# A change to a kernel

A Trainium2 kernel in raw Bass. Each change is traced through the code before it is run; then its result is given, and at the end why.

## The inputs

From the reference program:

~~~python
kernel_name = 'mk_prb_d1_jaxref_r4_607e33'
_drawn_inputs = setup_inputs
def setup_inputs(seed: int=0):
    np.random.seed(seed)
    _w = jnp.asarray
    def _L0_attn_setup():
        import jax, jax.numpy as jnp
        import numpy as np
        EMBED_DIM = 256
        NUM_HEADS = 16
        HEAD_DIM = EMBED_DIM // NUM_HEADS
        SCALING = HEAD_DIM ** (-0.5)
        key = jax.random.key(seed)
        k1, k2, k3, k4, k5 = jax.random.split(key, 5)
        B, S, E, H = (2, 512, EMBED_DIM, NUM_HEADS)
        x = jax.random.normal(k1, (B, S, E), dtype=jnp.float32)
        W_A = jax.random.normal(k2, (H, E), dtype=jnp.float32) * E ** (-0.5)
        W_V = jax.random.normal(k3, (E, E), dtype=jnp.float32) * E ** (-0.5)
        W_O = jax.random.normal(k4, (E, E), dtype=jnp.float32) * E ** (-0.5)
        b_O = jax.random.normal(k5, (E,), dtype=jnp.float32) * 0.01
        return {'x': x, 'W_A': W_A, 'W_V': W_V, 'W_O': W_O, 'b_O': b_O}
    _L0_attn_in = _L0_attn_setup()
    def _L0_ffn_setup():
        import jax, jax.numpy as jnp
        import numpy as np
        B, S, D, E, K = (4, 512, 256, 8, 2)
        H = 4 * D
        key = jax.random.key(seed)
        k0, k1, k2, k3 = jax.random.split(key, 4)
        x = jax.random.normal(k0, (B, S, D), dtype=jnp.float32)
        router_w = jax.random.normal(k1, (E, D), dtype=jnp.float32) * 0.02
        w1 = jax.random.normal(k2, (E, H, D), dtype=jnp.float32) * 0.02
        w2 = jax.random.normal(k3, (E, D, H), dtype=jnp.float32) * 0.02
        return {'x': x, 'router_w': router_w, 'w1': w1, 'w2': w2}
    _L0_ffn_in = _L0_ffn_setup()
    _d = {'L0_attn_x': _L0_attn_in['x'], 'L0_attn_W_A': _L0_attn_in['W_A'], 'L0_attn_W_V': _L0_attn_in['W_V'], 'L0_attn_W_O': _L0_attn_in['W_O'], 'L0_attn_b_O': _L0_attn_in['b_O'], 'L0_ffn_router_w': _L0_ffn_in['router_w'], 'L0_ffn_w1': _L0_ffn_in['w1'], 'L0_ffn_w2': _L0_ffn_in['w2']}
    _x0 = _d['L0_attn_x']
    _d['L0_attn_x'] = jax.random.normal(jax.random.fold_in(jax.random.key(seed), 1), (4, 1024, 256), dtype=_x0.dtype)
    del _x0
    return _d
def setup_inputs(seed=0):
    import zlib
    import numpy as np
    out = dict(_drawn_inputs(seed))
    spreads = {}
    factors = {'L0_attn_W_A': 2.862, 'L0_attn_b_O': 5.825}
    for name, (base, spread) in spreads.items():
        noise = np.random.default_rng([zlib.crc32(name.encode()), seed]).standard_normal(out[name].shape)
        drawn = base * np.exp(spread * noise) if base else spread * noise
        out[name] = jnp.asarray(drawn.astype(out[name].dtype))
    for name, factor in factors.items():
        out[name] = (out[name] * factor).astype(out[name].dtype)
    return out
~~~

## The kernel

This version passes the check below. Parts that the changes do not touch are left out, as marked.

~~~python
from contextlib import ExitStack
import concourse.bass as bass
from concourse import mybir
F32 = mybir.dt.float32
F16 = mybir.dt.float16
BF16 = mybir.dt.bfloat16
I32 = mybir.dt.int32
U32 = mybir.dt.uint32
ALU = mybir.AluOpType
ACT = mybir.ActivationFunctionType
AX = mybir.AxisListType
P = 128
B, S, D = 4, 1024, 256
NH, HD = 16, 16
NE, H = 8, 1024
TOK = B * S
NT = TOK // P
NJ = S // P
KD = D // P
KH = H // P
NP = 32
TS = 256
NTILE = (2 * TOK) // TS + NE - 1
NCOL = NTILE * TS // P
ROW = D + NE
PADROWS = 2 * P
NZ = S + P
HG = NH // NJ
NU = B * NJ
SH = 6
MAYBE = NU + NJ - SH
PC = 2
PIECE = 1024
NPIECE = NE * 4
PRE = 4
KB = 16
NBLK = 2 * NT // KB
NPAIR = NT // 2
BIG = 1e30
SCALE = float(HD) ** -0.5
EPS = 1e-5
C_ID, C_S, C_PAD, C_KEY, C_E = 0, P, P + NTILE, P + NTILE + NCOL, P + NTILE + NCOL + NE
C_F = C_E + NE
C_UT, C_ONE, C_NI = 0, P, 2 * P
C_B = 3 * P
C_TOK, C_IA, C_IR = 0, 2 * NT, 2 * NT + NCOL * KB
C_H = C_IR + P * KB
def build(nc, x, wlz, wvT, woT, b_o, w1T, w2T, const_f, const_b, const_h, zeros, out):
    x_g = x.rearrange("(b t p) d -> t p b d", p=P, t=NJ)
    x_cp = x.rearrange("(b a r) d -> b a (r d)", a=P, b=B)
    out_b = out[0:TOK, :].rearrange("(b a r) d -> b a (r d)", a=P, b=B)
    out_pair = out[0:TOK, :].rearrange("(g t p) d -> g p t d", p=P, t=2)
    w1_v = w1T.rearrange("e (k p) h -> e k p h", p=P)
    w2_v = w2T.rearrange("e (f c p) d -> e f p c d", p=P, f=2)
    with ExitStack() as ctx:
        xn_dram = nc.dram_tensor("xn_table", [TOK + PADROWS, ROW], F32).ap()
        z_dram = nc.dram_tensor("z_reversed", [B, NJ, HG, 2, NZ], BF16).ap()
        v_dram = nc.dram_tensor("v_halves", [P, 2 * NH * NJ * HD], BF16).ap()
        xn_g = xn_dram[0:TOK, :].rearrange("(b t p) d -> t p b d", p=P, t=NJ)
        xn_w8 = xn_dram[0:TOK, :].rearrange("(b t p) d -> p t b d", p=P, t=NJ)
        cursor = [16512]
        def sb(name, shape, dt, zone=None):
            size = 4 if dt in (F32, I32, U32) else 2
            for n in shape[1:]:
                size *= n
            c = cursor if zone is None else zone
            t = nc.alloc_sbuf_tensor_at(name, shape, dt, offset=c[0])
            c[0] += (size + 31) // 32 * 32
            return t
        w1_at = cursor[0]
        w1s = sb("w1s", [P, NE, 2, KD, H], BF16)
        w2_at = cursor[0]
        w2s = sb("w2s", [P, NE, KH, 2 * D], BF16)
        EXP = 2 * KD * H * 2
        xnT = sb("xnT", [P, NPAIR, 2 * D], F32, [w1_at + 4 * EXP])
        vtmp = sb("v_split3", [P, 2, NH, NJ, HD], BF16, [w1_at + 3 * EXP])
        ch = sb("const_h", [P, C_H], F16, [w1_at + 2 * EXP])
        xw = sb("x_normed", [P, NT, D], F32, [w2_at + 3 * EXP])
        zone = [w2_at + 3 * EXP]
        ohr = sb("onehot_r", [P, 2, P, KB], F16, zone)
        oha = sb("onehot_a", [P, 2, NCOL, KB], F16, zone)
        ohv = sb("onehot_v", [P, 2, NCOL, KB], F16, zone)
        ge = sb("tile_ge", [P, 2, NTILE, NE], F32, zone)
        idf = sb("list_f", [P, 2, NCOL], F32, zone)
        stage = [sb(f"w_stage{i}", [P, PIECE], F32, [w2_at + at * EXP + half * EXP // 2])
# ... lines 86 to 88 left out
        zone = [cursor[0]]
        vs = sb("v_split", [P, 3, 2, NH, NJ, HD], BF16)
        av = sb("attn_conv", [P, 3, 2, NH * HD, NJ // 2], F32, zone)
        assert zone[0] == cursor[0]
        zone = [cursor[0]]
        at = sb("attn_rows", [P, 4, D], F32, zone)
        y = sb("y", [P, 2, D], F32, zone)
        bo = sb("b_o", [P, D], F32, zone)
        xs = sb("x_sorted", [P, 2, 2, ROW], F32, zone)
        wo = sb("w_o", [P, KD, D], F32, zone)
        xT = sb("xT_split", [P, 2, KD, TS], BF16, zone)
        act = sb("gelu", [P, 2, 2 * TS], F32, zone)
        gh = sb("gelu_hi", [P, KH, TS], BF16, zone)
        gl_at = zone[0]
        gl = sb("gelu_lo", [P, KH, TS], BF16, zone)
        main_end = zone[0]
        zone = [cursor[0]]
# ... lines 106 to 109 left out
        t8 = sb("route_t8", [P, NT, NE], F32, zone)
# ... lines 111 to 123 left out
        zone = [gl_at]
# ... lines 125 to 145 left out
        tei = sb("tile_place", [P, NTILE + 1], I32)
        idt = sb("list", [P, NCOL], U32)
        g8 = sb("gate8", [P, 2, NE], F32)
        gate = sb("gate", [P, 2], F32)
        assert cursor[0] <= nc.sbuf_usable_end, (cursor[0], nc.sbuf_usable_end)
        bank = [ctx.enter_context(nc.psum_tensor(f"bank{i}", [P, 512], F32)) for i in range(4)]
        psz = ctx.enter_context(nc.psum_tensor("bank45", [P, 2, 512], F32))
        bank6 = ctx.enter_context(nc.psum_tensor("bank6", [P, 512], F32))
        bank7 = ctx.enter_context(nc.psum_tensor("bank7", [P, 512], F32))
        ps_t = (bank[0], bank[1], bank6, bank7)
        ps_lg = (bank[2], bank[3])
        ps_v = ps_t
        ps_cnt = bank[2][:, 0:2 * NE]
        ps_list = bank[2][:, P:P + NCOL]
        ps_h = [bank[0], bank[1], bank[2], bank[0]]
        ps_c = bank[3][:, 0:HG * P].rearrange("p (i c) -> p i c", c=HG * HD)
        ps_y = [psz[:, 0, 0:D], psz[:, 1, 0:D]]
        ps_x = bank6
        ps_ot, ps_o = bank7[:, 0:D], bank7[:, D:2 * D]
        ident = cf[:, C_ID:C_ID + P]
        def sems(text):
            return [ctx.enter_context(nc.semaphore(n)) for n in text.split()]
        cf_in, cb_in, ch_in, wcat_in, wv_in, wo_in, pads_out, x_out, xn_out, z_out, w8_out = sems(
            "cf_in cb_in ch_in wcat_in wv_in wo_in pads_out x_out xn_out z_out w8_out")
# ... lines 170 to 172 left out
        g_in = sems("g_in0 g_in1")
        v3_moved, acc_out = sems("v3_moved acc_out")
        consts_done, zpad_done, stats_done, aggr_done, std_done, rstd_done, coef_done, xn_done = sems(
            "consts_done zpad_done stats_done aggr_done std_done rstd_done coef_done xn_done")
# ... lines 177 to 179 left out
        ztp_done, zmax_done, zneg_done, zexp_done, zrec_done, zhi_done, zsplit_done = sems(
            "ztp_done zmax_done zneg_done zexp_done zrec_done zhi_done zsplit_done")
        route, rsub_done, route_exp, mask_done, gates_done, cnt_done, order_done = sems(
            "route rsub_done route_exp mask_done gates_done cnt_done order_done")
        cols_done, ohv_done, rows_done, listmm_done, list_done, tiles_done = sems(
            "cols_done ohv_done rows_done listmm_done list_done tiles_done")
        xtp_done, xhi_done, xlo_done, g1_done, gelu_done, glo_done, g2_done, y_done = sems(
            "xtp_done xhi_done xlo_done g1_done gelu_done glo_done g2_done y_done")
        g8_done, gate_done, conv_done, aoevac_done, aotp_done, aoT_done, wo_done, at_done = sems(
            "g8_done gate_done conv_done aoevac_done aotp_done aoT_done wo_done at_done")
        def evac_wait(eng, i):
            if i % 4 == 3:
                eng.wait_ge(evac_dve, i // 4 + 1)
            else:
                eng.wait_ge(evac_act, i - i // 4 + 1)
        def w_piece(place, q):
            if q < 2:
                return w1s[:, place, 0, q], w1s[:, place, 1, q], lambda s: s[:, :]
            half = w2s[:, place, (q - 2) * KH // 2:(q - 1) * KH // 2]
            return half[:, :, 0:D], half[:, :, D:2 * D], lambda s: s[:, :].rearrange("p (c d) -> p c d", d=D)
        def v_place(b):
            return vtmp if b == B - 1 else vs[:, b % (B - 1)]
        def acc_before(n):
            return 2 * n + min(max(n - 2, 0), NU) // 2
        def conv_at(n):
            if n < 4:
                return [PC + 2 * n, PC + 2 * n + 1]
            return [n + SH] if n + SH < NU else []
        def proj_at(n):
            if n < 4:
                return [0, 1] if n == 3 else []
            return [n - 2] if n - 2 < NU else []
        def for_tiles(eng, run):
            def units(n):
                run(n, [divmod(u, NJ) for u in conv_at(n)], [divmod(u, NJ) for u in proj_at(n)])
            for n in range(MAYBE):
                units(n)
            eng.wait_ge(tiles_done, 1)
            used = eng.value_load(tei[0:1, NTILE:NTILE + 1], min_val=2 * TOK // TS, max_val=NTILE)
            for n in range(MAYBE, NTILE):
                with eng.If(used > n):
                    units(n)
        block = ctx.enter_context(nc.Block())
        @block.sync
        def _(sp):
            def x_load(g):
                sp.dma_start(xw[:, B * g:B * (g + 1), :], x_g[g]).then_inc(x_in[g], 16)
            x_load(0)
            sp.dma_start(cf[:, :], const_f).then_inc(cf_in, 16)
            x_load(1)
            sp.dma_start(wcat[:, :, :], wlz.rearrange("(k p) n -> p k n", p=P)).then_inc(wcat_in, 16)
            for g in range(2, NJ):
                x_load(g)
            sp.dma_start(wv[:, :, :], wvT.rearrange("(k p) n -> p k n", p=P)).then_inc(wv_in, 16)
            sp.dma_start(cb[:, :], const_b).then_inc(cb_in, 16)
            sp.dma_start(ch[:, :], const_h).then_inc(ch_in, 16)
            for g in range(NJ):
                sp.wait_ge(xn_done, B * (g + 1))
                sp.dma_start(xn_g[g, :, :, 0:D], xw[:, B * g:B * (g + 1), :]).then_inc(xn_out, 16)
            sp.dma_start(xn_dram[TOK:TOK + PADROWS, :], zeros).then_inc(pads_out, 16)
            sp.dma_start(out[TOK:TOK + PADROWS, :], zeros[:, 0:D]).then_inc(pads_out, 16)
            sp.wait_ge(gates_done, 1)
            for j in range(NJ):
                sp.dma_start(xn_w8[:, j, :, D:ROW], t8[:, B * j:B * (j + 1), :]).then_inc(w8_out, 16)
            def load_piece(c):
                e = sp.value_load(e8i[0:1, 2, c // 4:c // 4 + 1], min_val=0, max_val=NE - 1)
                if c > PRE:
                    sp.wait_ge(wlo_done, c)
                _hi, _lo, view = w_piece(c // 4, c % 4)
                src = w1_v[e, c % 4] if c % 4 < 2 else w2_v[e, c % 4 - 2]
                sp.dma_start(view(stage[min(c, PRE)]), src).then_inc(stage_in[min(c, PRE)], 16)
            def toeplitz(u):
                src = z_dram[u // NJ, u % NJ]
                src = bass.AP(src.tensor, src.offset, [[1, P], [NZ, HG * 2], [1, S]])
                sp.dma_start(tz[:, u % 2].rearrange("p h l s -> p (h l) s"), src).then_inc(T_in[u % 2], 16)
            sp.wait_ge(order_done, 1)
            for c in range(PRE):
                load_piece(c)
            sp.wait_ge(zsplit_done, 1)
            for b in range(B):
                sp.dma_start(z_dram[b].rearrange("u h l s -> (u h) l s"), zhl[NP * b:NP * b + NH, :, :]
                             ).then_inc(z_out, 16)
            sp.wait_ge(z_out, 16 * B)
            for u in range(2):
                toeplitz(u)
            load_piece(PRE)
            sp.wait_ge(list_done, 1)
            sp.dma_start(wo[:, :, :], woT.rearrange("(k p) n -> p k n", p=P)).then_inc(wo_in, 16)
            sp.dma_start(bo[:, :], b_o.partition_broadcast(P)).then_inc(wo_in, 16)
            sp.wait_ge(vlo_done, NPAIR)
            sp.dma_start(v_dram[:, :], vtmp[:, :, :, :, :].rearrange("p l h j d -> p (l h j d)")
                         ).then_inc(v3_moved, 16)
            def reload(u):
                if u + 2 < NU:
                    sp.wait_ge(conv_done, u + 1)
                    toeplitz(u + 2)
            for u in range(PC):
                reload(u)
            for n in range(MAYBE):
                if 0 < n and n + PRE < NPIECE:
                    load_piece(n + PRE)
                for u in conv_at(n):
                    reload(u)
                if n == NJ + 1:
                    sp.wait_ge(aotp_done, NJ)
                    sp.wait_ge(v3_moved, 16)
                    sp.dma_start(vs[:, 0].rearrange("p l h j d -> p (l h j d)"),
                                 v_dram[:, :]).then_inc(v3_moved, 16)
        @block.gpsimd
        def _(pool):
            nc.gpsimd.memset(zhl[:, :, S:NZ], 0.0).then_inc(zpad_done, 1)
            for q in range(B):
                pool.wait_ge(x_in[2 * q + 1], 16)
                nc.gpsimd.dma_start(out_b[q], x_cp[q]).then_inc(x_out, 16)
            def gather(n):
                for m in range(2):
                    nc.gpsimd.indirect_dma_start(
                        out=xs[:, n % 2, m, :], out_offset=None, in_=xn_dram[:, :],
                        in_offset=bass.IndirectOffsetOnAxis(ap=idt[:, 2 * n + m:2 * n + m + 1], axis=0),
                    ).then_inc(g_in[n % 2], 16)
            def tile(n, convs, projs):
                ahead = acc_before(n)
                if n + 2 < NTILE:
                    pool.wait_ge(gate_done, n + 1)
                    pool.wait_ge(xtp_done, n + 1)
                    gather(n + 2)
                if projs and projs[-1][1] % 2 == 1:
                    add_rows(*projs[-1], ahead)
                    ahead = ahead + 1
                for m in range(2):
                    pool.wait_ge(y_done, 2 * n + m + 1)
                    if n == 0:
                        pool.wait_ge(x_out, 16 * B)
                    if m == 0 and n > 0:
                        pool.wait_ge(acc_out, 16 * ahead)
                    nc.gpsimd.indirect_dma_start(
                        out=out[:, :], out_offset=bass.IndirectOffsetOnAxis(
                            ap=idt[:, 2 * n + m:2 * n + m + 1], axis=0),
                        in_=y[:, m, :], in_offset=None, compute_op=ALU.add,
                    ).then_inc(acc_out, 16)
                if n >= MAYBE - 1:
                    pool.wait_ge(acc_out, 16 * acc_before(n + 1))
            def add_rows(b, j, ahead):
                pool.wait_ge(at_done, NJ * b + j + 1)
                pool.wait_ge(acc_out, 16 * ahead)
                k = (j - 1) % 4
                nc.gpsimd.dma_start(out_pair[(NJ // 2) * b + j // 2], at[:, k:k + 2, :],
                                    accum_op=ALU.add).then_inc(acc_out, 16)
            pool.wait_ge(xn_out, 16 * NJ)
            pool.wait_ge(w8_out, 16 * NJ)
            pool.wait_ge(pads_out, 32)
            pool.wait_ge(z_out, 16 * B)
            pool.wait_ge(list_done, 1)
            gather(0)
            gather(1)
            for_tiles(pool, tile)
        @block.scalar
        def _(a):
            def std_of(g):
                a.wait_ge(aggr_done, B * (g + 1))
                nc.scalar.activation(std[:, B * g:B * (g + 1)], mv[:, B * g:B * (g + 1), 1], ACT.Sqrt,
                                     bias=eps[:, :]).then_inc(std_done, 1)
            def norm(t):
                if t % B == 0:
                    a.wait_ge(coef_done, t // B + 1)
                nc.scalar.activation(xw[:, t, :], xw[:, t, :], ACT.Identity, bias=nmr[:, t:t + 1],
                                     scale=rstd[:, t:t + 1]).then_inc(xn_done, 1)
            def turned_in(i):
                if i % 4 == 3:
                    return
                a.wait_ge(tp_done, i + 1)
                nc.scalar.activation(xnT[:, i, :], ps_t[i % 4][:, :], ACT.Copy).then_inc(evac_act, 1)
            def v_hi(i):
                a.wait_ge(vmm_done, i + 1)
                b, j = i // 4, 2 * (i % 4)
                nc.scalar.activation(v_place(b)[:, 0, :, j:j + 2, :].rearrange("p h j d -> p j h d"),
                                     ps_v[i % 4].rearrange("p (j h d) -> p j h d", j=2, h=NH),
                                     ACT.Copy).then_inc(vhi_done, 1)
            def v_lo(i):
                a.wait_ge(vneg_done, i + 1)
                b, j = i // 4, 2 * (i % 4)
                nc.scalar.activation(v_place(b)[:, 1, :, j:j + 2, :].rearrange("p h j d -> p j h d"),
                                     ps_v[i % 4].rearrange("p (j h d) -> p j h d", j=2, h=NH),
                                     ACT.Copy).then_inc(vlo_done, 1)
            def split_hi(n, place, q):
                hi, _lo, view = w_piece(place, q)
                if n < 0:
                    a.wait_ge(stage_in[n + PRE], 16)
                    s = stage[n + PRE]
                else:
                    a.wait_ge(stage_in[PRE], 16 * (n + 1))
                    s = stage[PRE]
                nc.scalar.activation(hi, view(s), ACT.Copy).then_inc(whi_done, 1)
            def evacuate(u, b, j):
                a.wait_ge(conv_done, u + 1)
                dst = av[:, b % (B - 1), :, HG * HD * j:HG * HD * (j + 1), :].rearrange("p f c i -> p f i c")
                nc.scalar.activation(dst, ps_c.rearrange("p (f i) c -> p f i c", f=2),
                                     ACT.Copy).then_inc(aoevac_done, 1)
            a.wait_ge(consts_done, 1)
            nc.scalar.activation(warm[:, :], eps[:, :], ACT.Sqrt)
            std_of(0)
            for g in range(NJ):
                for t in range(B * g, B * (g + 1)):
                    norm(t)
                if g + 1 < NJ:
                    std_of(g + 1)
                if g >= 1:
                    turned_in(2 * g - 2)
                    turned_in(2 * g - 1)
                if g == 6:
                    a.wait_ge(lg_done, NT // 2)
                    nc.scalar.activation(lgz[:, 0:NT // 2, :].rearrange("p t n -> p (t n)"), ps_lg[0][:, :],
                                         ACT.Copy).then_inc(lgA_done, 1)
            turned_in(NPAIR - 2)
            turned_in(NPAIR - 1)
            for i in range(NPAIR):
# ... lines 396 to 410 left out
                                         scale=zst[:, 3:4]).then_inc(zhi_done, 1)
                if i >= NPAIR - PRE:
                    c = i - (NPAIR - PRE)
                    split_hi(c - PRE, 0, c)
            v_lo(NPAIR - 1)
            nc.scalar.activation(warm[:, :], eps[:, :], ACT.Gelu)
            def x_hi(n):
                a.wait_ge(xtp_done, n + 1)
                nc.scalar.activation(xT[:, 0].rearrange("p k n -> p (k n)"), ps_x[:, :],
                                     ACT.Copy).then_inc(xhi_done, 1)
            def turned(b, j):
                a.wait_ge(aotp_done, NJ * b + j + 1)
                nc.scalar.activation(aoT[:, :, ::-1], ps_ot.rearrange("p (k n) -> p k n", k=KD),
                                     ACT.Copy).then_inc(aoT_done, 1)
            def tile(n, convs, projs):
                for q in range(4):
                    a.wait_ge(g1_done, 4 * n + q + 1)
                    if n > 0 or q >= 2:
                        a.wait_ge(glo_done, 4 * n + q - 1)
                    nc.scalar.activation(act[:, q % 2, :], ps_h[q][:, :], ACT.Gelu)
                    nc.scalar.activation(gh[:, 2 * q:2 * q + 2, :].rearrange("p c n -> p (c n)"), ps_h[q][:, :],
                                         ACT.Gelu).then_inc(gelu_done, 1)
                if len(convs) == 2:
                    evacuate(NJ * convs[0][0] + convs[0][1], *convs[0])
                if n + 1 < NTILE:
                    x_hi(n + 1)
                if projs:
                    turned(*projs[0])
                if convs:
                    evacuate(NJ * convs[-1][0] + convs[-1][1], *convs[-1])
                if len(projs) == 2:
                    turned(*projs[1])
                if n + PRE < NPIECE:
                    split_hi(n, *divmod(n + PRE, 4))
            x_hi(0)
            for u in range(PC):
                evacuate(u, 0, u)
            a.wait_ge(xn_out, 16 * NJ)
            for_tiles(a, tile)
        @block.tensor
        def _(pe):
            def turn(i):
                pe.wait_ge(xn_done, 2 * i + 2)
                if i >= 4:
                    evac_wait(pe, i - 4)
                for t in range(2):
                    for k in range(KD):
                        ins = nc.tensor.transpose(ps_t[i % 4][:, (2 * t + k) * P:(2 * t + k + 1) * P],
                                                  xw[:, 2 * i + t, k * P:(k + 1) * P], ident)
                ins.then_inc(tp_done, 1)
            def logits(i):
                evac_wait(pe, i)
                for t in (2 * i, 2 * i + 1):
                    to = ps_lg[t // (NT // 2)][:, t % (NT // 2) * NP:(t % (NT // 2) + 1) * NP]
                    for k in range(KD):
                        ins = nc.tensor.matmul(to, xnT[:, i, (2 * (t % 2) + k) * P:(2 * (t % 2) + k + 1) * P],
                                               wcat[:, k, :], start=(k == 0), stop=(k == KD - 1),
                                               skip_group_check=True)
                    ins.then_inc(lg_done, 1)
# ... lines 470 to 481 left out
            def minus_hi(i):
                b, j = i // 4, 2 * (i % 4)
                pe.wait_ge(vhi_done, i + 1)
                nc.tensor.matmul(ps_v[i % 4].rearrange("p (j h d) -> p j h d", j=2, h=NH), cb[:, C_NI:C_NI + P],
                                 v_place(b)[:, 0, :, j:j + 2, :].rearrange("p h j d -> p j h d"),
                                 start=False, stop=True, skip_group_check=True).then_inc(vneg_done, 1)
            def z_turn():
                pe.wait_ge(lgA_done, 1)
                pe.wait_ge(lgB_done, 1)
                for j in range(NJ):
                    ins = nc.tensor.transpose(psz[:, j // 4, (j % 4) * P:(j % 4 + 1) * P],
                                              lgz[:, B * j:B * (j + 1), :].rearrange("p b n -> p (b n)"), ident)
                ins.then_inc(ztp_done, 1)
            def counts():
                pe.wait_ge(mask_done, 1)
                nc.tensor.matmul(ps_cnt[:, 0:NE], cb[:, C_ONE:C_ONE + P], prefix[:, :, NT - 1],
                                 start=True, stop=True, skip_group_check=True)
                nc.tensor.matmul(ps_cnt[:, NE:2 * NE], cb[:, C_UT:C_UT + P], prefix[:, :, NT - 1],
                                 start=True, stop=True, skip_group_check=True).then_inc(cnt_done, 1)
            def list_block(u):
                pe.wait_ge(rows_done, u + 1)
                pe.wait_ge(ohv_done, u + 1)
                for k in range(KB):
                    ins = nc.tensor.matmul(ps_list, ohr[:, u % 2, :, k], ohv[:, u % 2, :, k],
                                           start=(u == 0 and k == 0), stop=(u == NBLK - 1 and k == KB - 1),
                                           skip_group_check=True)
                ins.then_inc(listmm_done, 1)
# ... lines 509 to 532 left out
            def convolve(u, b, j):
                pe.wait_ge(T_in[j % 2], 16 * (NJ // 2 * b + j // 2) + 16)
                if b == B - 1 and j == 0:
                    pe.wait_ge(v3_moved, 32)
                if u > 0:
                    pe.wait_ge(aoevac_done, u)
                for h in range(HG):
                    for k in range(NJ):
                        for tl, vl in ((0, 0), (0, 1), (1, 0)):
                            v = vs[:, b % (B - 1), vl, HG * j + h, 0:NJ - k, :]
                            ins = nc.tensor.matmul(ps_c[:, k:NJ, h * HD:(h + 1) * HD],
                                                   tz[:, j % 2, h, tl, (NJ - 1 - k) * P:(NJ - k) * P],
                                                   v,
                                                   start=(k == 0 and tl + vl == 0),
                                                   stop=(k == NJ - 1 and tl == 1), skip_group_check=True)
                ins.then_inc(conv_done, 1)
            def x_turn(n):
                pe.wait_ge(g_in[n % 2], 32 * (n // 2) + 32)
                if n > 0:
                    pe.wait_ge(xlo_done, n)
                for k in range(KD):
                    for m in range(2):
                        ins = nc.tensor.transpose(ps_x[:, k * TS + m * P:k * TS + (m + 1) * P],
                                                  xs[:, n % 2, m, k * P:(k + 1) * P], ident)
                ins.then_inc(xtp_done, 1)
            def turn_out(b, j):
                if j == 0:
                    pe.wait_ge(aoevac_done, NJ * b + NJ)
                if b + j > 0:
                    pe.wait_ge(at_done, NJ * b + j)
                for c in range(KD):
                    ins = nc.tensor.transpose(ps_ot[:, c * P:(c + 1) * P],
                                              av[:, b % (B - 1), j // 4, c * P:(c + 1) * P, j % 4], ident)
                ins.then_inc(aotp_done, 1)
            def project_out(b, j):
                pe.wait_ge(aoT_done, NJ * b + j + 1)
                for c in range(KD):
                    ins = nc.tensor.matmul(ps_o, aoT[:, c, :], wo[:, c, :], start=(c == 0), stop=(c == KD - 1))
                ins.then_inc(wo_done, 1)
            def tile(n, convs, projs):
                e = pe.value_load(tei[0:1, n:n + 1], min_val=0, max_val=NE - 1)
                pe.wait_ge(xlo_done, n + 1)
                split = 4 * (n // 4)
                if n < NPIECE:
                    pe.wait_ge(wlo_done, split + 2)
                for q in range(4):
                    if q == 3:
                        pe.wait_ge(gelu_done, 4 * n + 1)
                    elif n > 0:
                        pe.wait_ge(gelu_done, 4 * n if q == 0 else 4 * n + q - 3)
                    for c in (2 * q, 2 * q + 1):
                        o = ps_h[q][:, (c % 2) * TS:(c % 2 + 1) * TS]
                        for k in range(KD):
                            for wl, xl in ((0, 0), (0, 1), (1, 0)):
                                ins = nc.tensor.matmul(o, w1s[:, e, wl, k, c * P:(c + 1) * P], xT[:, xl, k, :],
                                                       start=(k == 0 and wl + xl == 0),
                                                       stop=(k == KD - 1 and wl == 1))
                    ins.then_inc(g1_done, 1)
                if len(convs) == 2:
                    convolve(NJ * convs[0][0] + convs[0][1], *convs[0])
                if n + 1 < NTILE:
                    x_turn(n + 1)
                if n == 3:
                    pe.wait_ge(wo_in, 32)
                if projs:
                    turn_out(*projs[0])
                if convs:
                    convolve(NJ * convs[-1][0] + convs[-1][1], *convs[-1])
                if projs and convs:
                    project_out(*projs[0])
                if len(projs) == 2:
                    turn_out(*projs[1])
                if n < NPIECE:
                    pe.wait_ge(wlo_done, split + 4)
                for m in range(2):
                    if n > 0:
                        pe.wait_ge(y_done, 2 * n + m - 1)
                    for c in range(KH):
                        if m == 0 and c % 2 == 0:
                            pe.wait_ge(glo_done, 4 * n + c // 2 + 1)
                        hi, lo = gh[:, c, m * P:(m + 1) * P], gl[:, c, m * P:(m + 1) * P]
                        nc.tensor.matmul(ps_y[m], hi, w2s[:, e, c, D:2 * D], start=(c == 0), stop=False)
                        nc.tensor.matmul(ps_y[m], hi, w2s[:, e, c, 0:D], start=False, stop=False)
                        ins = nc.tensor.matmul(ps_y[m], lo, w2s[:, e, c, 0:D], start=False, stop=(c == KH - 1))
                    ins.then_inc(g2_done, 1)
                    if m == 0 and projs and (len(projs) == 2 or not convs):
                        project_out(*projs[-1])
            convolve(0, 0, 0)
            pe.wait_ge(vlo_done, NPAIR)
            x_turn(0)
            convolve(1, 0, 1)
            pe.wait_ge(tiles_done, 1)
            for_tiles(pe, tile)
        @block.vector
        def _(v):
            nc.vector.memset(eps[:, :], EPS).then_inc(consts_done, 1)
# ... lines 629 to 632 left out
            def stats(t):
                if t % B == 0:
                    v.wait_ge(x_in[t // B], 16)
                nc.vector.bn_stats(st[:, t % NJ, :], xw[:, t, :]).then_inc(stats_done, 1)
            def aggr(t):
                v.wait_ge(stats_done, t + 1)
                nc.vector.bn_aggr(mv[:, t, :], st[:, t % NJ, :]).then_inc(aggr_done, 1)
            def coefs(g):
                lo, hi = B * g, B * (g + 1)
                v.wait_ge(std_done, g + 1)
                nc.vector.reciprocal(rstd[:, lo:hi], std[:, lo:hi]).then_inc(rstd_done, 1)
                v.wait_ge(rstd_done, g + 1)
                nc.vector.scalar_tensor_tensor(nmr[:, lo:hi], mv[:, lo:hi, 0], -1.0, rstd[:, lo:hi],
                                               ALU.mult, ALU.mult).then_inc(coef_done, 1)
            def turned_in(i):
                v.wait_ge(tp_done, i + 1)
                nc.vector.tensor_copy(xnT[:, i, :], ps_t[i % 4][:, :]).then_inc(evac_dve, 1)
            for t in range(NT):
                stats(t)
                if t >= 1:
                    aggr(t - 1)
                if t % B == 1 and t > B:
                    coefs(t // B - 1)
                if t % NJ == NJ - 1 and t > NJ:
                    turned_in(4 * (t // NJ) - 1)
            aggr(NT - 1)
            coefs(NJ - 1)
            turned_in(NPAIR - 1)
            v.wait_ge(lg_done, NT)
            nc.vector.tensor_copy(lgz[:, NT // 2:NT, :].rearrange("p t n -> p (t n)"), ps_lg[1][:, :]
                                  ).then_inc(lgB_done, 1)
            done = [0]
            def step(ins):
                done[0] += 1
                ins.then_inc(route, 1)
                v.wait_ge(route, done[0])
            def wide(col):
                return col.unsqueeze(2).to_broadcast([P, NT, NE])
# ... lines 671 to 675 left out
            def flat(z):
                return z[:, :, :].rearrange("p a b -> p (a b)")
# ... lines 678 to 773 left out
            step(nc.vector.tensor_reduce(tef[:, NTILE:NTILE + 1], e[0], AX.X, ALU.add))
            nc.vector.tensor_copy(tei[:, :], tef[:, :]).then_inc(tiles_done, 1)
            def split_lo(n, place, q):
                hi, lo, view = w_piece(place, q)
                v.wait_ge(whi_done, n + PRE + 1)
                s = stage[n + PRE] if n < 0 else stage[PRE]
                nc.vector.tensor_tensor(lo, view(s), hi, ALU.subtract).then_inc(wlo_done, 1)
            def x_lo(n):
                v.wait_ge(xhi_done, n + 1)
                nc.vector.tensor_tensor(xT[:, 1].rearrange("p k n -> p (k n)"), ps_x[:, :],
                                        xT[:, 0].rearrange("p k n -> p (k n)"), ALU.subtract).then_inc(xlo_done, 1)
            def gates(n):
                v.wait_ge(g_in[n % 2], 32 * (n // 2) + 32)
                nc.vector.tensor_tensor(g8[:, :, :], xs[:, n % 2, :, D:ROW],
                                        teoh[:, n:n + 1, :].to_broadcast([P, 2, NE]),
                                        ALU.mult).then_inc(g8_done, 1)
                v.wait_ge(g8_done, n + 1)
                nc.vector.tensor_reduce(gate[:, :], g8[:, :, :], AX.X, ALU.add).then_inc(gate_done, 1)
            def rows(b, j):
                v.wait_ge(wo_done, NJ * b + j + 1)
                nc.vector.tensor_tensor(at[:, j % 4, :], ps_o, bo[:, :], ALU.add).then_inc(at_done, 1)
            def tile(n, convs, projs):
                for q in range(4):
                    v.wait_ge(gelu_done, 4 * n + q + 1)
                    nc.vector.tensor_tensor(gl[:, 2 * q:2 * q + 2, :].rearrange("p c n -> p (c n)"),
                                            act[:, q % 2, :],
                                            gh[:, 2 * q:2 * q + 2, :].rearrange("p c n -> p (c n)"),
                                            ALU.subtract).then_inc(glo_done, 1)
                more = n + 1 < NTILE
                if more:
                    x_lo(n + 1)
                if n == 3:
                    v.wait_ge(wo_in, 32)
                if projs and convs:
                    rows(*projs[0])
                if n + PRE < NPIECE:
                    split_lo(n, *divmod(n + PRE, 4))
                for m in range(2):
                    v.wait_ge(g2_done, 2 * n + m + 1)
                    if n > 0:
                        v.wait_ge(acc_out, 16 * acc_before(n))
                    nc.vector.tensor_scalar(y[:, m, :], ps_y[m], gate[:, m:m + 1], None,
                                            ALU.mult).then_inc(y_done, 1)
                    if m == 0 and projs and (len(projs) == 2 or not convs):
                        rows(*projs[-1])
                if more:
                    gates(n + 1)
            for q in range(PRE):
                split_lo(q - PRE, 0, q)
            x_lo(0)
            gates(0)
            for_tiles(v, tile)
def kernel(**inputs):
    import numpy as np
    import ml_dtypes
    import concourse.bacc as bacc
    from concourse import mybir as mb
    from concourse.bass_utils import run_bass_kernel_spmd as run
    cf = np.zeros((P, C_F), np.float32)
    cf[:, C_ID:C_ID + P] = np.eye(P)
    cf[:, C_S:C_S + NTILE] = np.arange(NTILE)
    cf[:, C_PAD:C_PAD + NCOL] = TOK // 2 + (np.arange(NCOL) % 2)[None, :] * P + np.arange(P)[:, None]
    cf[:, C_KEY:C_KEY + NE] = NE - 1 - np.arange(NE)
    cf[:, C_E:C_E + NE] = np.arange(NE)
    cb = np.zeros((P, C_B), np.float32)
    cb[:, C_UT:C_UT + P] = np.triu(np.ones((P, P)), 1)
    cb[:, C_ONE:C_ONE + P] = 1
    cb[:, C_NI:C_NI + P] = -np.eye(P)
    cb = cb.astype(ml_dtypes.bfloat16)
    tok = np.arange(NT) % B * S + np.arange(NT) // B * P
    tok = tok[None, :] + np.arange(P)[:, None] - TOK // 2
    ch = np.zeros((P, C_H), np.float16)
    ch[:, C_TOK:C_TOK + 2 * NT] = np.repeat(tok + (tok >= 0), 2, axis=1)
    ch[:, C_IA:C_IA + NCOL * KB] = np.repeat(np.arange(NCOL), KB)
    ch[:, C_IR:C_IR + P * KB] = np.repeat(np.arange(P) + 1, KB)
    def laid(a, *order):
        a = np.asarray(a)
        return np.ascontiguousarray(a.transpose(order) if order else a)
    wlz = np.zeros((D, NP), np.float32)
    wlz[:, 0:NH] = laid(inputs["L0_attn_W_A"], 1, 0)
    wlz[:, NH:NH + NE] = laid(inputs["L0_ffn_router_w"], 1, 0)
    arrays = {
        "x": laid(inputs["L0_attn_x"]).reshape(TOK, D),
        "wlz": wlz,
        "wvT": laid(inputs["L0_attn_W_V"], 1, 0),
        "woT": laid(inputs["L0_attn_W_O"], 1, 0),
        "b_o": laid(inputs["L0_attn_b_O"]),
        "w1T": laid(inputs["L0_ffn_w1"], 0, 2, 1),
        "w2T": laid(inputs["L0_ffn_w2"], 0, 2, 1),
        "const_f": cf,
        "const_b": cb,
        "const_h": ch,
        "zeros": np.zeros((PADROWS, ROW), np.float32),
    }
    nc = bacc.Bacc("TRN2", target_bir_lowering=False, num_devices=1)
    args = [nc.dram_tensor(n, a.shape, mb.dt.from_np(a.dtype), kind="ExternalInput").ap() for n, a in arrays.items()]
    args.append(nc.dram_tensor("out", (TOK + PADROWS, D), F32, kind="ExternalOutput").ap())
    build(nc, *args)
    r = run(nc, [arrays], core_ids=[0])
    return r.results[0]["out"][0:TOK].reshape(B, S, D)
~~~

## The check

Each version is built for the chip and then run in the instruction-level simulator with its race detector on. The run must end, and the outputs must be finite and agree with the reference within bounds. A version can fail by a data race, a semaphore race, a deadlock, NaN or inf, wrong values, a read of memory that it has not written, or a refusal by the build. The simulator fills memory that was never written with NaN and refuses most reads of bytes that still belong to an earlier tile. The race detector takes semaphore waits and drains, with what follows from them, as order. Queue order serves between TensorE's matmuls and transposes, except in the row-tile case below; on another engine it does not order a compute instruction's write after an earlier compute instruction's read, whatever the distance. It also counts as data races, when nothing orders them, two engines on one PSUM bank and 32-partition quadrant, reads included; two matmuls from different row tiles of one tiling mode into one bank and quadrant; and two Pool instructions in which different Q7 cores both read or both write the same 16 partitions, the cores being counted from each operand's start partition. A wait on an engine's compute instruction covers its earlier compute instructions. Most reads of SBUF or PSUM bytes last written under another tensor's name are refused, padding included.

## Change 1, to the kernel above

~~~diff
--- before.py
+++ after.py
@@ -76,6 +76,8 @@
         vtmp = sb("v_split3", [P, 2, NH, NJ, HD], BF16, [w1_at + 3 * EXP])
         ch = sb("const_h", [P, C_H], F16, [w1_at + 2 * EXP])
         xw = sb("x_normed", [P, NT, D], F32, [w2_at + 3 * EXP])
+        xh = [sb(f"x_halves{i}", [P, NT // 2, 2, D], BF16, [at]) for i, at in enumerate((w1_at, w2_at))]
+        xh_f = [sb(f"x_halves_words{i}", [P, NT // 2, D], F32, [at]) for i, at in enumerate((w1_at, w2_at))]
         zone = [w2_at + 3 * EXP]
         ohr = sb("onehot_r", [P, 2, P, KB], F16, zone)
         oha = sb("onehot_a", [P, 2, NCOL, KB], F16, zone)
@@ -94,6 +96,7 @@
         at = sb("attn_rows", [P, 4, D], F32, zone)
         y = sb("y", [P, 2, D], F32, zone)
         bo = sb("b_o", [P, D], F32, zone)
+        xs_h = sb("x_sorted_halves", [P, 2, 2, 2 * ROW], BF16, [zone[0]])
         xs = sb("x_sorted", [P, 2, 2, ROW], F32, zone)
         wo = sb("w_o", [P, KD, D], F32, zone)
         xT = sb("xT_split", [P, 2, KD, TS], BF16, zone)
@@ -160,7 +163,6 @@
         ps_h = [bank[0], bank[1], bank[2], bank[0]]
         ps_c = bank[3][:, 0:HG * P].rearrange("p (i c) -> p i c", c=HG * HD)
         ps_y = [psz[:, 0, 0:D], psz[:, 1, 0:D]]
-        ps_x = bank6
         ps_ot, ps_o = bank7[:, 0:D], bank7[:, D:2 * D]
         ident = cf[:, C_ID:C_ID + P]
         def sems(text):
@@ -183,8 +185,8 @@
             "route rsub_done route_exp mask_done gates_done cnt_done order_done")
         cols_done, ohv_done, rows_done, listmm_done, list_done, tiles_done = sems(
             "cols_done ohv_done rows_done listmm_done list_done tiles_done")
-        xtp_done, xhi_done, xlo_done, g1_done, gelu_done, glo_done, g2_done, y_done = sems(
-            "xtp_done xhi_done xlo_done g1_done gelu_done glo_done g2_done y_done")
+        xT_in, hl_hi, hl_done, g1_done, gelu_done, glo_done, g2_done, y_done = sems(
+            "xT_in hl_hi hl_done g1_done gelu_done glo_done g2_done y_done")
         g8_done, gate_done, conv_done, aoevac_done, aotp_done, aoT_done, wo_done, at_done = sems(
             "g8_done gate_done conv_done aoevac_done aotp_done aoT_done wo_done at_done")
         def evac_wait(eng, i):
@@ -234,8 +236,9 @@
             sp.dma_start(cb[:, :], const_b).then_inc(cb_in, 16)
             sp.dma_start(ch[:, :], const_h).then_inc(ch_in, 16)
             for g in range(NJ):
-                sp.wait_ge(xn_done, B * (g + 1))
-                sp.dma_start(xn_g[g, :, :, 0:D], xw[:, B * g:B * (g + 1), :]).then_inc(xn_out, 16)
+                sp.wait_ge(hl_done, g + 1)
+                k = B * (g % (NJ // 2))
+                sp.dma_start(xn_g[g, :, :, 0:D], xh_f[2 * g // NJ][:, k:k + B, :]).then_inc(xn_out, 16)
             sp.dma_start(xn_dram[TOK:TOK + PADROWS, :], zeros).then_inc(pads_out, 16)
             sp.dma_start(out[TOK:TOK + PADROWS, :], zeros[:, 0:D]).then_inc(pads_out, 16)
             sp.wait_ge(gates_done, 1)
@@ -252,6 +255,13 @@
                 src = z_dram[u // NJ, u % NJ]
                 src = bass.AP(src.tensor, src.offset, [[1, P], [NZ, HG * 2], [1, S]])
                 sp.dma_start(tz[:, u % 2].rearrange("p h l s -> p (h l) s"), src).then_inc(T_in[u % 2], 16)
+            def x_turn(n):
+                sp.wait_ge(g_in[n % 2], 32 * (n // 2) + 32)
+                if n > 0:
+                    sp.wait_ge(g1_done, 4 * n)
+                for m in range(2):
+                    sp.dma_start(xT[:, :, :, m * P:(m + 1) * P].rearrange("p l k n -> p (l k) n"),
+                                 xs_h[:, n % 2, m, 0:2 * D], transpose=True).then_inc(xT_in, 16)
             sp.wait_ge(order_done, 1)
             for c in range(PRE):
                 load_piece(c)
@@ -264,6 +274,7 @@
                 toeplitz(u)
             load_piece(PRE)
             sp.wait_ge(list_done, 1)
+            x_turn(0)
             sp.dma_start(wo[:, :, :], woT.rearrange("(k p) n -> p k n", p=P)).then_inc(wo_in, 16)
             sp.dma_start(bo[:, :], b_o.partition_broadcast(P)).then_inc(wo_in, 16)
             sp.wait_ge(vlo_done, NPAIR)
@@ -278,6 +289,7 @@
             for n in range(MAYBE):
                 if 0 < n and n + PRE < NPIECE:
                     load_piece(n + PRE)
+                x_turn(n + 1)
                 for u in conv_at(n):
                     reload(u)
                 if n == NJ + 1:
@@ -285,6 +297,11 @@
                     sp.wait_ge(v3_moved, 16)
                     sp.dma_start(vs[:, 0].rearrange("p l h j d -> p (l h j d)"),
                                  v_dram[:, :]).then_inc(v3_moved, 16)
+            sp.wait_ge(tiles_done, 1)
+            used = sp.value_load(tei[0:1, NTILE:NTILE + 1], min_val=2 * TOK // TS, max_val=NTILE)
+            for n in range(MAYBE, NTILE - 1):
+                with sp.If(used > n):
+                    x_turn(n + 1)
         @block.gpsimd
         def _(pool):
             nc.gpsimd.memset(zhl[:, :, S:NZ], 0.0).then_inc(zpad_done, 1)
@@ -301,7 +318,7 @@
                 ahead = acc_before(n)
                 if n + 2 < NTILE:
                     pool.wait_ge(gate_done, n + 1)
-                    pool.wait_ge(xtp_done, n + 1)
+                    pool.wait_ge(xT_in, 32 * (n + 1))
                     gather(n + 2)
                 if projs and projs[-1][1] % 2 == 1:
                     add_rows(*projs[-1], ahead)
@@ -344,6 +361,10 @@
                     a.wait_ge(coef_done, t // B + 1)
                 nc.scalar.activation(xw[:, t, :], xw[:, t, :], ACT.Identity, bias=nmr[:, t:t + 1],
                                      scale=rstd[:, t:t + 1]).then_inc(xn_done, 1)
+            def halves_hi(g):
+                k = B * (g % (NJ // 2))
+                nc.scalar.activation(xh[2 * g // NJ][:, k:k + B, 0, :], xw[:, B * g:B * (g + 1), :],
+                                     ACT.Copy).then_inc(hl_hi, 1)
             def turned_in(i):
                 if i % 4 == 3:
                     return
@@ -386,6 +407,7 @@
                 if g >= 1:
                     turned_in(2 * g - 2)
                     turned_in(2 * g - 1)
+                halves_hi(g)
                 if g == 6:
                     a.wait_ge(lg_done, NT // 2)
                     nc.scalar.activation(lgz[:, 0:NT // 2, :].rearrange("p t n -> p (t n)"), ps_lg[0][:, :],
@@ -414,10 +436,6 @@
                     split_hi(c - PRE, 0, c)
             v_lo(NPAIR - 1)
             nc.scalar.activation(warm[:, :], eps[:, :], ACT.Gelu)
-            def x_hi(n):
-                a.wait_ge(xtp_done, n + 1)
-                nc.scalar.activation(xT[:, 0].rearrange("p k n -> p (k n)"), ps_x[:, :],
-                                     ACT.Copy).then_inc(xhi_done, 1)
             def turned(b, j):
                 a.wait_ge(aotp_done, NJ * b + j + 1)
                 nc.scalar.activation(aoT[:, :, ::-1], ps_ot.rearrange("p (k n) -> p k n", k=KD),
@@ -432,8 +450,6 @@
                                          ACT.Gelu).then_inc(gelu_done, 1)
                 if len(convs) == 2:
                     evacuate(NJ * convs[0][0] + convs[0][1], *convs[0])
-                if n + 1 < NTILE:
-                    x_hi(n + 1)
                 if projs:
                     turned(*projs[0])
                 if convs:
@@ -442,7 +458,6 @@
                     turned(*projs[1])
                 if n + PRE < NPIECE:
                     split_hi(n, *divmod(n + PRE, 4))
-            x_hi(0)
             for u in range(PC):
                 evacuate(u, 0, u)
             a.wait_ge(xn_out, 16 * NJ)
@@ -546,15 +561,6 @@
                                                    start=(k == 0 and tl + vl == 0),
                                                    stop=(k == NJ - 1 and tl == 1), skip_group_check=True)
                 ins.then_inc(conv_done, 1)
-            def x_turn(n):
-                pe.wait_ge(g_in[n % 2], 32 * (n // 2) + 32)
-                if n > 0:
-                    pe.wait_ge(xlo_done, n)
-                for k in range(KD):
-                    for m in range(2):
-                        ins = nc.tensor.transpose(ps_x[:, k * TS + m * P:k * TS + (m + 1) * P],
-                                                  xs[:, n % 2, m, k * P:(k + 1) * P], ident)
-                ins.then_inc(xtp_done, 1)
             def turn_out(b, j):
                 if j == 0:
                     pe.wait_ge(aoevac_done, NJ * b + NJ)
@@ -571,7 +577,7 @@
                 ins.then_inc(wo_done, 1)
             def tile(n, convs, projs):
                 e = pe.value_load(tei[0:1, n:n + 1], min_val=0, max_val=NE - 1)
-                pe.wait_ge(xlo_done, n + 1)
+                pe.wait_ge(xT_in, 32 * (n + 1))
                 split = 4 * (n // 4)
                 if n < NPIECE:
                     pe.wait_ge(wlo_done, split + 2)
@@ -590,8 +596,6 @@
                     ins.then_inc(g1_done, 1)
                 if len(convs) == 2:
                     convolve(NJ * convs[0][0] + convs[0][1], *convs[0])
-                if n + 1 < NTILE:
-                    x_turn(n + 1)
                 if n == 3:
                     pe.wait_ge(wo_in, 32)
                 if projs:
@@ -619,7 +623,6 @@
                         project_out(*projs[-1])
             convolve(0, 0, 0)
             pe.wait_ge(vlo_done, NPAIR)
-            x_turn(0)
             convolve(1, 0, 1)
             pe.wait_ge(tiles_done, 1)
             for_tiles(pe, tile)
@@ -644,6 +647,12 @@
                 v.wait_ge(rstd_done, g + 1)
                 nc.vector.scalar_tensor_tensor(nmr[:, lo:hi], mv[:, lo:hi, 0], -1.0, rstd[:, lo:hi],
                                                ALU.mult, ALU.mult).then_inc(coef_done, 1)
+            def halves_lo(g):
+                k = B * (g % (NJ // 2))
+                half = xh[2 * g // NJ]
+                v.wait_ge(hl_hi, g + 1)
+                nc.vector.tensor_tensor(half[:, k:k + B, 1, :], xw[:, B * g:B * (g + 1), :], half[:, k:k + B, 0, :],
+                                        ALU.subtract).then_inc(hl_done, 1)
             def turned_in(i):
                 v.wait_ge(tp_done, i + 1)
                 nc.vector.tensor_copy(xnT[:, i, :], ps_t[i % 4][:, :]).then_inc(evac_dve, 1)
@@ -655,8 +664,12 @@
                     coefs(t // B - 1)
                 if t % NJ == NJ - 1 and t > NJ:
                     turned_in(4 * (t // NJ) - 1)
+                if t % B == 3 and t >= 3 * B:
+                    halves_lo(t // B - 3)
             aggr(NT - 1)
             coefs(NJ - 1)
+            for g in range(NJ - 3, NJ):
+                halves_lo(g)
             turned_in(NPAIR - 1)
             v.wait_ge(lg_done, NT)
             nc.vector.tensor_copy(lgz[:, NT // 2:NT, :].rearrange("p t n -> p (t n)"), ps_lg[1][:, :]
@@ -778,10 +791,6 @@
                 v.wait_ge(whi_done, n + PRE + 1)
                 s = stage[n + PRE] if n < 0 else stage[PRE]
                 nc.vector.tensor_tensor(lo, view(s), hi, ALU.subtract).then_inc(wlo_done, 1)
-            def x_lo(n):
-                v.wait_ge(xhi_done, n + 1)
-                nc.vector.tensor_tensor(xT[:, 1].rearrange("p k n -> p (k n)"), ps_x[:, :],
-                                        xT[:, 0].rearrange("p k n -> p (k n)"), ALU.subtract).then_inc(xlo_done, 1)
             def gates(n):
                 v.wait_ge(g_in[n % 2], 32 * (n // 2) + 32)
                 nc.vector.tensor_tensor(g8[:, :, :], xs[:, n % 2, :, D:ROW],
@@ -800,8 +809,6 @@
                                             gh[:, 2 * q:2 * q + 2, :].rearrange("p c n -> p (c n)"),
                                             ALU.subtract).then_inc(glo_done, 1)
                 more = n + 1 < NTILE
-                if more:
-                    x_lo(n + 1)
                 if n == 3:
                     v.wait_ge(wo_in, 32)
                 if projs and convs:
@@ -820,7 +827,6 @@
                     gates(n + 1)
             for q in range(PRE):
                 split_lo(q - PRE, 0, q)
-            x_lo(0)
             gates(0)
             for_tiles(v, tile)
 def kernel(**inputs):
~~~

### Trace

1. The hunks in order:
   - Layout: adds `xh` (BF16) and `xh_f` (F32) over the same bytes at `w1_at` and `w2_at`, and `xs_h` (BF16) over `xs`.
   - Names: drops `ps_x` (bank6). Semaphores `xtp_done, xhi_done, xlo_done` become `xT_in, hl_hi, hl_done`.
   - SP: `xn_g` stores read `xh_f` after `hl_done`. A new `x_turn` does two transposing DMAs from `xs_h` into `xT`. Calls go before the `wo` load, in the MAYBE loop, and in an `If` tail.
   - Pool: the gather waits on `xT_in`.
   - ACT: adds `halves_hi`, drops `x_hi`.
   - PE: drops `x_turn`; `tile` waits on `xT_in`.
   - DVE: adds `halves_lo`, drops `x_lo`.

2. Sizes. EXP is 2*2*1024*2 = 8192 bytes. `xh[0]` takes 16*2*256*2 = 16384 bytes, so it covers `w1_at` to +2 EXP, and `ch` starts exactly at +2 EXP. `xh[1]` ends at `w2_at` + 2 EXP, while `xw` starts at +3 EXP. `xs_h` has 2*2*528*2 = 4224 bytes and `xs` has 2*2*264*4 = 4224. No space grows. The stage placement is partly left out.

3. Bit layout. For a token tile, `xh` holds 256 hi halves and then 256 lo halves, 1024 bytes, which is 256 F32 words of `xh_f`. The store moves F32 to F32 with no cast, and ROW keeps its 8 gate words. In `xs_h`, halves 0:512 are hi then lo. The destination `(l k) n` takes columns c*128+p, so c = 0,1 are hi and 2,3 are lo. The values would be the intended ones.

4. Legality of the transpose. It is issued from SP (HWDGE), writes SBUF, has a 2-byte dtype and 128 partitions. Source offsets are multiples of 1056 = 33*32 bytes, and destination offsets of 256 bytes. All listed constraints hold. The Trainium skill does not say whether a [128, 512] source with a [128, 4, 128] destination is accepted by the builder.

5. Does SP hang at `x_turn(0)`? It waits for `g_in[0]` at 32. `gather(0)` needs `xn_out`, `w8_out`, `pads_out` and `z_out`, whose DMAs SP issued earlier, and `list_done`, which SP itself waits for before `x_turn(0)`. Not a hang on the printed lines.

6. Does the loop hang? At n=0 SP runs `x_turn(1)`, waiting for `g1_done` 4. Tile 0 needs `xT_in` 32 (from `x_turn(0)`) and `wlo_done` 2. Convolutions 2 and 3 use Toeplitz loads that `reload(0)` and `reload(1)` issue before the loop. At n=9 `x_turn(10)` needs `g1_done` 40 and `g_in[0]` 192; `gather(10)` is in Pool tile 8, behind `xT_in` 288. At n=33 `x_turn(34)` needs `gather(34)`, issued in tile 32. The tail has n = 34..37, giving turns 35..38, each under `used > n`, as the consumers' preceding tile is. Every wait has an earlier producer.

7. Could `xT` be overwritten while matmuls read it? `x_turn(n+1)` waits `g1_done` 4(n+1), which is all `w1s` matmuls of tile n. PE reads after `xT_in` 32(n+1), the full count of both DMAs of each turn. Turn n+1 cannot be issued until tile n passed its wait, so no partial count of a later pair can fill it. Pool's `xT_in` wait also guards the `xs` slot; `gate_done` guards the gate words. Ordered.

8. Removed waits. `x_lo` and `x_hi` carried the order on bank6 and `xT`, and both accesses go with them. The `gate` RAW on DVE still has a chain: `gl` subtraction of tile n, `glo_done`, ACT's q=2 gelu, `gelu_done`, then the `y` multiply.

9. Is `halves_hi(g)` ordered behind the norms it reads? ACT writes `xw` in `norm`, incrementing `xn_done`, and `halves_hi` reads the same `xw` tiles. No ACT wait covers group g: for g=0 there is only `std_of(1)` with `aggr_done` 8; for g≥1 `turned_in(2*g-1)` waits `tp_done` 2g, which implies `xn_done` 4g, the earlier groups. At least one other activation (`std_of`, or `turned_in` in the last trip) stands between. The Trainium skill, on the Vector engine page, reports a same-engine read-after-write as stale without a semaphore, ACT's accumulator used as a scale included, and says one intervening DVE op removed it. The check's wording names queue order insufficient for a write after a read; for this read after a write it stays a possible race, not a certain one.

10. `halves_lo(g)` waits `hl_hi` g+1, which covers ACT's norms and the hi write. It writes the lo half under `x_halves`, then `hl_done`. DVE calls: g = 0 at t=15, up to g = 4 at t=31, then 5..7. Eight in all, matching SP's waits 1..8. ACT's `halves_hi(g)` needs nothing that DVE issues behind `halves_lo(g)`, so no cycle.

11. Who writes the bytes that the store reads? SP runs `sp.dma_start(xn_g[g, :, :, 0:D], xh_f[2 * g // NJ][:, k:k + B, :])`. The tensor is `x_halves_words0` for g=0. The only printed writers of those bytes ahead of the store are `halves_hi` and `halves_lo`, both through `xh`, whose name is `x_halves0`. Nothing writes under `x_halves_words0`. The check refuses most reads of bytes last written under another tensor's name. This happens for g=0, right after `hl_done` 1, on every schedule.

12. The same question for `xs_h`: the gathers write `out=xs[:, n % 2, m, :]`, name `x_sorted`, and the transposing DMA reads `xs_h`, name `x_sorted_halves`. The same refusal would follow at `x_turn(0)`, later.

13. Reuse of the `xh` bytes by `w1s` place 0: ACT's `split_hi(-4)` waits `stage_in`, whose DMA follows `order_done` on SP. Whether `xn_out` is waited on before `order_done` lies in left-out lines, so it is not decided.

14. Ranking. The read through `x_halves_words0` is certain and comes at the first table store. The `xs_h` read is the same fault later. The ACT read of step 9 comes earlier but only possibly counts. A builder refusal of the transpose shape is possible with no line for it. The forecast is a refused read of bytes held under another tensor's name.

Verdict before the run: it reads memory that it has not written, or goes out of bounds (chance of passing: 10 in 100).

### Result

The version failed with a data race.

~~~text
RaceCondition: Single-core race (core 0)
READ(x_normed_54) without proper synchronization with prior op WRITE(x_normed_54) which is Activation instruction #3, but this READ is only synchronized with Activation instructions through #2.
Prior Instruction I-1696 : ACT Activation wait:S[coef_done]>=1 out=[dt.float32@x_normed_54_set:[[8192, 128], [1, 256]]] in=[dt.float32@x_normed_54_set:[[8192, 128], [1, 256]], dt.float32@minus_mean_rstd_108_set:[[32, 128], [1, 1]], dt.float32@rstd_107_set:[[32, 128], [1, 1]], 0] func=ActivationFunctionType.Identity  update:S[xn_done]++1
Current Instruction I-1702 : ACT Activation out=[dt.bfloat16@x_halves0_55_set:[[8192, 128], [512, 4], [1, 256]]] in=[dt.float32@x_normed_54_set:[[8192, 128], [1, 1024]], 0, 1, 0] func=ActivationFunctionType.Copy  update:S[hl_hi]++1
~~~

## Trying a fix

Step 9 found it: `norm` writes `x_normed` (#3, `xn_done`), and `halves_hi` reads it with only #2 covered. A wait on `xn_done` supplies order. Steps 11 to 13's two foreign-name reads and undecided reuse, plus likely early `xT` reuse, are mended too.

~~~diff
--- before.py
+++ after.py
@@ -78,5 +78,4 @@
         xw = sb("x_normed", [P, NT, D], F32, [w2_at + 3 * EXP])
         xh = [sb(f"x_halves{i}", [P, NT // 2, 2, D], BF16, [at]) for i, at in enumerate((w1_at, w2_at))]
-        xh_f = [sb(f"x_halves_words{i}", [P, NT // 2, D], F32, [at]) for i, at in enumerate((w1_at, w2_at))]
         zone = [w2_at + 3 * EXP]
         ohr = sb("onehot_r", [P, 2, P, KB], F16, zone)
@@ -97,5 +96,4 @@
         y = sb("y", [P, 2, D], F32, zone)
         bo = sb("b_o", [P, D], F32, zone)
-        xs_h = sb("x_sorted_halves", [P, 2, 2, 2 * ROW], BF16, [zone[0]])
         xs = sb("x_sorted", [P, 2, 2, ROW], F32, zone)
         wo = sb("w_o", [P, KD, D], F32, zone)
@@ -239,5 +237,6 @@
                 sp.wait_ge(hl_done, g + 1)
                 k = B * (g % (NJ // 2))
-                sp.dma_start(xn_g[g, :, :, 0:D], xh_f[2 * g // NJ][:, k:k + B, :]).then_inc(xn_out, 16)
+                words = xh[2 * g // NJ][:, k:k + B, :, :].rearrange("p t l d -> p t (l d)").bitcast(F32)
+                sp.dma_start(xn_g[g, :, :, 0:D], words).then_inc(xn_out, 16)
             sp.dma_start(xn_dram[TOK:TOK + PADROWS, :], zeros).then_inc(pads_out, 16)
             sp.dma_start(out[TOK:TOK + PADROWS, :], zeros[:, 0:D]).then_inc(pads_out, 16)
@@ -262,6 +261,7 @@
                 for m in range(2):
                     sp.dma_start(xT[:, :, :, m * P:(m + 1) * P].rearrange("p l k n -> p (l k) n"),
-                                 xs_h[:, n % 2, m, 0:2 * D], transpose=True).then_inc(xT_in, 16)
+                                 xs[:, n % 2, m, 0:D].bitcast(BF16), transpose=True).then_inc(xT_in, 16)
             sp.wait_ge(order_done, 1)
+            sp.wait_ge(xn_out, 16 * NJ)
             for c in range(PRE):
                 load_piece(c)
@@ -275,5 +275,4 @@
             load_piece(PRE)
             sp.wait_ge(list_done, 1)
-            x_turn(0)
             sp.dma_start(wo[:, :, :], woT.rearrange("(k p) n -> p k n", p=P)).then_inc(wo_in, 16)
             sp.dma_start(bo[:, :], b_o.partition_broadcast(P)).then_inc(wo_in, 16)
@@ -281,4 +280,6 @@
             sp.dma_start(v_dram[:, :], vtmp[:, :, :, :, :].rearrange("p l h j d -> p (l h j d)")
                          ).then_inc(v3_moved, 16)
+            sp.wait_ge(tiles_done, 1)
+            x_turn(0)
             def reload(u):
                 if u + 2 < NU:
@@ -363,4 +364,5 @@
                                      scale=rstd[:, t:t + 1]).then_inc(xn_done, 1)
             def halves_hi(g):
+                a.wait_ge(xn_done, B * (g + 1))
                 k = B * (g % (NJ // 2))
                 nc.scalar.activation(xh[2 * g // NJ][:, k:k + B, 0, :], xw[:, B * g:B * (g + 1), :],
~~~

ACT waits for all B * (g + 1) norms before `halves_hi(g)`, closing the race. Reinterpreting views keep the names `x_halves` and `x_sorted`. SP waits for all `xn_out` stores before weight loads, and turns tile 0 only after `vlo_done` and `tiles_done`; their printed producers need nothing from SP behind these waits. The risks are the builder's acceptance of the size-changing view and of the [128, 4, 128] transpose destination, and a hidden order in left-out lines. Chance of passing: 50 in 100.

The patched version failed with a semaphore race.

~~~text
SemaphoreRace: The program ends on core 0 but no engine of the core is ordered after these semaphore increments. Wait for each on core 0 before the program ends (a plain Pool drain also waits for Pool's own DMAs):
  semaphore $170 xT_in: SP (I-886) (incremented it to 1104), SP (I-887) (incremented it to 1120)
~~~

### A second try, on top of the first

The first fault and the mended ones no longer show; another that they hid does. The message says that nothing on the core is ordered after SP's increments of `xT_in` to 1104 and 1120. Each `x_turn` adds 32, so 1120 is 35 turns, 0 to 34. SP issues `x_turn(34)` at n = 33, the last pass of the MAYBE loop. Its only waiters, Pool and PE in tile 34, ask for 32 * 35 = 1120, but that tile runs only if `used > 34`. Here it did not, so the change's prefetch was left unobserved. The tail has the same slip: whenever `used` is below NTILE, its last taken `If` starts a turn that no tile reads. One repair is a wait by an engine for exactly the turns issued. SP issues them under the same branches, so its own waits match every count.

~~~diff
--- before.py
+++ after.py
@@ -301,7 +301,9 @@
             sp.wait_ge(tiles_done, 1)
             used = sp.value_load(tei[0:1, NTILE:NTILE + 1], min_val=2 * TOK // TS, max_val=NTILE)
+            sp.wait_ge(xT_in, 32 * (MAYBE + 1))
             for n in range(MAYBE, NTILE - 1):
                 with sp.If(used > n):
                     x_turn(n + 1)
+                    sp.wait_ge(xT_in, 32 * (n + 2))
         @block.gpsimd
         def _(pool):
~~~

MAYBE is 34, so the first wait asks for 1120, the total after turns 0 to 34. Each taken tail branch adds turn n + 1 and waits for 32 * (n + 2), up to 1248 at n = 37. A skipped branch issues nothing and waits for nothing. All counts are reached by DMAs that SP has already issued, so no deadlock arises. The remaining risk is the comparison of values, should the hi and lo halves or columns land otherwise than traced. Chance of passing: 88 in 100.

The patched version passed the check.

The pass confirms the `xn_done` wait, the reinterpreting views and the closing `xT_in` waits as a set; it was not run on a chip. Both reported races are cured, and the transposing loads stay. The `xn_out`, `vlo_done` and `tiles_done` waits on SP were not tested alone; the early `xT` reuse was guessed from left-out lines. They may add needless order: the weight loads now wait for all `xn_out` stores, and `x_turn(0)` for `vlo_done` and `tiles_done`.

## Why change 1 failed

The check takes semaphore waits and drains, with what follows from them, as order, and among compute instructions queue order only between TensorE's matmuls and transposes, except in the row-tile case. Before the change every printed reader of the normed tiles on another engine waited on `xn_done`, and ACT itself read none back. The added `halves_hi` reads them back on ACT, and no wait covered the norms of its group.

The second fault has its own rule: every DMA's increment must have some engine ordered after it when the program ends. Before the change the prefetched turn was done by PE's transposes, with no DMA's increment to be left over; `x_hi(n + 1)` and `x_lo(n + 1)`, inside tile n, waited for it even if its tile never ran.

The effect of the first race on a chip is unclear. The Trainium skill's Vector engine page reports stale same-engine reads, a ScalarE accumulator output used as the next `scale` included, and says that one intervening DVE op removed them. Here `std_of(1)` intervenes on ACT instead.

The trace in hindsight. Step 9 reached the exact pair and did not commit to it: "for this read after a write it stays a possible race, not a certain one". It took the check's sentence about a write after an earlier read as the whole rule. Step 14 therefore ranked it wrongly.

Step 9 also misstates a count: `turned_in` returns at once when `i % 4 == 3`, so at g=2 the last wait is `tp_done` 3, which implies `xn_done` 6, not 8. Either way group g is uncovered.

Steps 11 and 12 named reads through `x_halves_words0` and `x_sorted_halves`, names that nothing writes. By the check's rule both would be refused, but no run reached them with the aliases in place: the first stopped earlier, and the patched version removes both declarations.

Step 6 asked whether each wait has a producer, and not whether each DMA's increment has a waiter. It listed the tail's branches without following the last turn when the tile after it is skipped. Step 4's doubt about the transpose shape is settled: the build accepted it.

To carry over. When a change adds an instruction, on an engine other than TensorE, that reads what earlier instructions of the same engine wrote, find the semaphore wait or drain, direct or through another engine, that covers the last of those writes. Under this check neither queue order nor an instruction in between replaces it. When it adds a prefetching DMA, also find the wait, or for Pool's own DMAs the drain, that covers the last one if its consumer is skipped.
